# A change to a kernel

A Trainium2 kernel in raw Bass. Each change is traced through the code before it is run; then its result is given, and at the end why.

## The inputs

From the reference program:

~~~python
kernel_name = 'mk_flamingo_gated_d2_seqx_r4_6a0ac6'
~~~

The reference program's inputs, by name, type and shape:

~~~text
x: float32 [8, 512, 256]
ctx_1024: float32 [8, 512, 256]
mask_Bx1xS2_if1: int32 [8, 1, 512]
g_xattn: float32 [2]
g_ffn: float32 [2]
L0_xattn_wq: float32 [256, 256]
L0_xattn_bq: float32 [256]
L0_xattn_wk: float32 [256, 256]
L0_xattn_bk: float32 [256]
L0_xattn_wv: float32 [256, 256]
L0_xattn_bv: float32 [256]
L0_xattn_wo: float32 [256, 256]
L0_xattn_bo: float32 [256]
L0_ffn_wg: float32 [256, 8]
L0_ffn_fc1_w: float32 [8, 1024, 256]
L0_ffn_fc1_b: float32 [8, 1024]
L0_ffn_fc2_w: float32 [8, 1024, 256]
L0_ffn_fc2_b: float32 [8, 256]
L0_ffn_ln_gamma: float32 [256]
L0_ffn_ln_beta: float32 [256]
L1_xattn_q_map: float32 [256, 256]
L1_xattn_k_map: float32 [256, 256]
L1_xattn_v_map: float32 [256, 256]
L1_xattn_output_map: float32 [256, 256]
L1_ffn_weight: float32 [256, 256]
L1_ffn_bias: float32 [256]
~~~

## The kernel

This version passes the check below. Parts that the changes do not touch are left out, as marked.

~~~python
from contextlib import ExitStack
import concourse.bass as bass
from concourse import mybir
F32 = mybir.dt.float32
BF16 = mybir.dt.bfloat16
F32R = mybir.dt.float32r
I32 = mybir.dt.int32
U32 = mybir.dt.uint32
ACT = mybir.ActivationFunctionType
ALU = mybir.AluOpType
AX = mybir.AxisListType
ds = bass.ds
P = 128
B, SEQ, D = 8, 512, 256
TPB = SEQ // P
NT = B * TPB
N = B * SEQ
KD = D // P
H, DH = 16, 16
G, HG = 4, 4
# ... lines 21 to 34 left out
FP8_MAX = 448.0
# ... lines 36 to 39 left out
def need(e, sem, value):
    if not isinstance(value, int) or value > 0:
        e.wait_ge(sem, value)
def rounds(e, lag, lead=0):
    def run(body):
        first, last = (lag + 3) // 2, (B - lead) // 2
# ... lines 46 to 68 left out
class Chain:
    def __init__(self, sem, per=0):
        self.sem, self.per, self.base, self.k = sem, per, 0, 0
    def begin(self, i):
        self.i, self.k = i, 0
    def end(self):
        assert self.k == self.per, (self.sem, self.k, self.per)
    def did(self, ins):
        ins.then_inc(self.sem, 1)
        self.k += 1
        return self.k
    def wait(self, eng, k=None):
        k = self.k if k is None else k
        need(eng, self.sem, self.i * self.per + k)
def build(nc, a, out, stop=99):
    ctx = ExitStack()
    with ctx:
        S = Shared()
        S.nc, S.a, S.out, S.w = nc, a, out, {}
        S.sem = lambda name: ctx.enter_context(nc.semaphore(name))
        S.stage_sems, S.sems_ctx = [], ExitStack()
        S.gates = S.sem("gates")
        def sb(name, shape, dt=F32):
            return ctx.enter_context(nc.sbuf_tensor(name, shape, dt))
# ... lines 93 to 95 left out
        S.X = sb("X", [P, NT, D])
        S.BIG = sb("BIG", [P, NT, D])
        S.ident = sb("ident", [P, P])
        S.identb = sb("identb", [P, P], BF16)
        S.onesb = sb("onesb", [P, P], BF16)
        S.triu = sb("triu", [P, P], BF16)
        S.onesrow = sb("onesrow", [1, P])
        S.rank8 = sb("rank8", [P, E])
        S.half = sb("half", [P, TPB])
        S.tg = sb("tg", [P, 4])
        for w in ("wq0", "wk0", "wv0", "wo0", "wq1", "wk1", "wv1", "wo1"):
# ... lines 107 to 112 left out
        S.b1T = sb("b1T", [P, E * KF])
        S.idx = sb("idx", [P, 2, NT])
        S.gate = sb("gate", [P, 2, NT])
        S.logit = sb("logit", [P, NT, E])
        S.onehot = sb("onehot", [P, 2 * E, NT], BF16)
# ... lines 118 to 123 stand in the diff
        S.extra = [dram(f"extra{l}", (6, N), BF16) for l in range(2)]
        S.disp = dram("disp", (E * CAP + 2 * N, D))
        S.ybuf = dram("ybuf", (E * CAP + P, D))
        stages = [setup, project, lambda S: attention(S, 0), route, place, experts, combine,
                  lambda S: attention(S, 1), merge, quantise]
        for n, stage in enumerate(stages):
# ... lines 130 to 132 left out
def scope(S, n):
    ctx = ExitStack()
    nc = S.nc
    return (ctx, lambda name, shape, dt=F32: ctx.enter_context(nc.sbuf_tensor(f"{n}_{name}", shape, dt)),
            lambda name, shape, dt=F32: ctx.enter_context(nc.psum_tensor(f"{n}_{name}", shape, dt)),
# ... lines 138 to 142 left out
    for sem in S.stage_sems:
        e.sem_clear(sem)
    S.stage_sems = []
def setup(S):
    nc, a = S.nc, S.a
    ctx, sb, ps, sem = scope(S, "s")
    with ctx:
# ... lines 150 to 159 left out
        ld_raw, ld, ld_mask, ld_g = sem("ld_raw"), sem("ld"), sem("ld_mask"), sem("ld_g")
        id0, idd, tr, ev, vc, st = sem("id0"), sem("idd"), sem("tr"), sem("ev"), sem("vc"), sem("st")
        with nc.Block() as block:
            @block.sync
            def _(e):
# ... lines 165 to 171 left out
                for w, src in (("wq1", "L1_xattn_q_map"), ("wk1", "L1_xattn_k_map"),
                               ("wv1", "L1_xattn_v_map"), ("wo1", "L1_xattn_output_map"), ("wg", "L0_ffn_wg")):
                    e.dma_start(S.w[w][:, :, :], a[src].rearrange("(k p) o -> p k o", p=P)).then_inc(ld, 16)
                    n += 1
                for w, src in (("bq", "L0_xattn_bq"), ("bk", "L0_xattn_bk")):
                    e.dma_start(S.w[w][:, :], a[src].rearrange("(k p) -> p k", p=P)).then_inc(ld, 16)
# ... lines 178 to 190 left out
            def _(e):
                e.memset(S.ident[:, :], 0.0).then_inc(id0, 1)
                e.memset(S.onesb[:, :], 1.0).then_inc(id0, 1)
                e.memset(S.half[:, :], -0.5).then_inc(idd, 1)
                e.memset(S.onesrow[:, :], 1.0).then_inc(idd, 1)
                need(e, id0, 2)
                e.affine_select(out=S.ident[:, :], in_=S.ident[:, :], compare_op=ALU.not_equal, fill=1.0,
                                base=0, pattern=[[-1, P]], channel_multiplier=1).then_inc(idd, 1)
                e.affine_select(out=S.triu[:, :], in_=S.onesb[:, :], compare_op=ALU.is_ge, fill=0.0,
                                base=0, pattern=[[1, P]], channel_multiplier=-1).then_inc(idd, 1)
                e.iota(S.rank8[:, :], pattern=[[-1, E]], base=E, channel_multiplier=0,
                       allow_small_or_imprecise_dtypes=True).then_inc(idd, 1)
            @block.tensor
            def _(e):
                need(e, idd, 5)
                need(e, ld_raw, 80)
                for j in range(4):
                    for k in range(KD):
                        for t in range(KD):
                            e.transpose(pw[j][:, k, t, :], raw[j][:, t, k * P:(k + 1) * P], S.ident[:, :]).then_inc(tr, 1)
                e.transpose(pb[:, :], b1raw[:, :], S.ident[0:E * KF, 0:E * KF]).then_inc(tr, 1)
            @block.scalar
            def _(e):
                need(e, ld_g, 32)
                e.activation(S.tg[:, :], gl[:, :], ACT.Tanh).then_inc(ev, 1)
                for j, w in enumerate(("wq0", "wk0", "wv0", "wo0")):
                    need(e, tr, 4 * j + 4)
                    e.activation(S.w[w][:, :, :], pw[j][:, :, :, :], ACT.Copy).then_inc(ev, 1)
                need(e, tr, 17)
                e.activation(S.b1T[:, :], pb[:, :], ACT.Copy).then_inc(ev, 1)
            @block.vector
            def _(e):
                c = Chain(vc)
                c.begin(0)
                c.did(e.memset(mzero[:, :, :], 0.0))
                c.did(e.memset(mone[:, :, :], 1.0))
                need(e, ld_mask, 16)
                c.did(e.tensor_scalar(mf[:, 0, :], mi[:, :], 0.0, -1.0, ALU.not_equal, ALU.add))
                c.wait(e)
                c.did(e.tensor_scalar(mf[:, 1, :], mf[:, 0, :], 1.0e9, None, ALU.mult))
                c.wait(e)
                split3(e, c, mf[:, 1, :], mf[:, 2, :], mparts[:, 0, :], mparts[:, 1, :], mparts[:, 2, :])
                need(e, idd, 5)
                c.did(e.tensor_copy(S.identb[:, :], S.ident[:, :]))
# ... lines 235 to 242 left out
class Norm:
    def __init__(self, S, sb, sem, n="", sets=2):
        self.S, self.sets = S, sets
# ... lines 246 to 251 left out
    def stats(self, e, b, j, src):
        need(e, self.agg, b * TPB)
        gate(self.S, e)
        for t in range(TPB):
            e.bn_stats(self.stats6[:, t, :], src[:, t, :]).then_inc(self.stated, 1)
# ... lines 257 to 260 left out
    def power(self, e, b, j):
        need(e, self.agg, (b + 1) * TPB)
        gate(self.S, e)
        e.tensor_scalar(self.var[j][:, :], self.mv[j][:, :, 1], 1e-5, None, ALU.add).then_inc(self.vard, 1)
        need(e, self.vard, b + 1)
        e.tensor_tensor(self.rstd[j][:, :], self.var[j][:, :], self.S.half[:, :], ALU.pow).then_inc(self.powed, 1)
    def apply(self, e, b, j, src, dst):
        need(e, self.agg, (b + 1) * TPB)
        need(e, self.powed, b + 1)
        for t in range(TPB):
            e.tensor_scalar(dst[:, t, :], src[:, t, :], self.mv[j][:, t, 0:1], self.rstd[j][:, t:t + 1],
                            ALU.subtract, ALU.mult).then_inc(self.normed, 1)
    def wait(self, e, b):
        need(e, self.normed, (b + 1) * TPB)
# ... lines 275 to 281 left out
def project(S):
    nc, a = S.nc, S.a
    ctx, sb, ps, sem = scope(S, "p")
    with ctx:
# ... lines 286 to 293 left out
        jobs = ("k0", "k1", "q0")
        full = {j: sb(f"full_{j}", [P, KD, SEQ]) for j in jobs}
        rest = {j: sb(f"rest_{j}", [P, KD, SEQ]) for j in jobs}
        va = [sb(f"va{l}", [P, TPB, H, VW]) for l in range(2)]
        pT = [ps(f"pT{j}", [P, KD, SEQ]) for j in range(2)]
        pJ = [ps(f"pJ{j}", [P, KD, SEQ]) for j in range(2)]
# ... lines 300 to 302 left out
        vc = sem("vc")
        pj = {j: sem(f"pj_{j}") for j in ("k0", "k1", "q0", "v0", "v1")}
        stp = {j: sem(f"stp_{j}") for j in jobs}
        vev = [sem(f"vev{l}") for l in range(2)]
        kst = {j: sem(f"kst_{j}") for j in ("k0", "k1", "q0", "v0", "v1")}
        FULL, P0, REST, P1, P2 = KD, KD + 1, KD + 2, KD + 3, KD + 4
        dst = {"k0": S.ks[0], "k1": S.ks[1], "q0": S.qs[0]}
# ... lines 310 to 316 stand in the diff
            need(e, mke, b)
            e.dma_start(mi[:, :], a["mask_Bx1xS2_if1"][ds(b, 1), 0, :].broadcast_to([P, SEQ])).then_inc(ld_m, 16)
            need(e, ld_x, 16 * b)
            e.dma_start(S.X[:, ds(b * TPB, TPB), :], a["x"][ds(b, 1), :, :].rearrange("o (t p) c -> p (o t) c", p=P)).then_inc(ld_x, 16)
        def store(e, j, b):
            if isinstance(b, int) and b < 0:
                return
            if j[0] == "v":
                l = int(j[1])
                need(e, vev[l], b + 1)
                e.dma_start(S.vs[l][ds(b * SEQ, SEQ), :].rearrange("(t p) c -> p t c", p=P),
                            va[l][:, :, :, :].rearrange("p t h c -> p t (h c)")).then_inc(kst[j], 16)
            else:
                need(e, stp[j], b * P2 + P2)
                for s in range(3):
                    store_part(e, dst[j], (Q_PLACE if j[0] == "q" else K_PLACE)[s], b, parts[j][:, s, :, :], kst[j])
        with nc.Block() as block:
            @block.sync
            def _(e):
                load(e, 0)
                @loop3(e, B)
                def _(b, last):
                    if not last:
                        load(e, b + 1)
# ... lines 341 to 351 stand in the diff
                    for t in range(KD):
                        for k in range(KD):
                            for pw, px in PASSES:
                                last = e.matmul(out[:, t, :], w[j][pw][:, k, t * P:(t + 1) * P], src[px][:, k, :],
# ... lines 356 to 358 left out
                def values(j, b, src):
                    for t in range(TPB):
                        for k in range(KD):
                            for px, pw in PASSES:
                                last = e.matmul(pV[:, t, :], src[px][:, k, t * P:(t + 1) * P], w[j][pw][:, k, :],
# ... lines 364 to 392 left out
            def _(e):
                @loop(e, B)
                def _(b):
                    nb.power(e, b, 0)
            @block.scalar
            def _(e):
                e.activation(bq4[:, :], S.w["bq"][:, :], ACT.Copy, scale=0.25).then_inc(one, 1)
                need(e, one, 2)
                for n, j in enumerate(raw):
                    e.activation(w[j][HI], raw[j][:, :, :], ACT.Copy).then_inc(whi, 1)
# ... lines 403 to 420 left out
                def _(b, last):
# ... lines 422 to 438 left out
                    for t in range(KD):
                        e.activation(full["q0"][:, t, :], pJ[0][:, t, :], ACT.Identity, bias=bq4[:, t:t + 1],
                                     scale=0.25).then_inc(stp["q0"], 1)
# ... lines 442 to 445 left out
            def _(e):
# ... lines 447 to 469 left out
                def remainder(j, b, first):
# ... lines 471 to 473 left out
                    else:
                        need(e, stp[j], b * P2 + P1)
                        e.tensor_tensor(parts[j][:, 2, :, :], rest[j][:, :, :], parts[j][:, 1, :, :], ALU.subtract).then_inc(stp[j], 1)
                @loop3(e, B)
                def _(b, last):
# ... lines 479 to 482 left out
                    for t in range(KD):
                        e.scalar_tensor_tensor(out=full["k0"][:, t, :], in0=pJ[0][:, t, :], scalar=S.w["bk"][:, t:t + 1],
                                               in1=mb[:, :], op0=ALU.add, op1=ALU.mult).then_inc(stp["k0"], 1)
# ... lines 486 to 489 left out
                    e.tensor_tensor(va[0][:, :, :, 0:DH], pV.rearrange("p t (h c) -> p t h c", h=H),
                                    S.w["bv_b"][:, :].rearrange("p (o h c) -> p o h c", o=1, h=H).broadcast_to([P, TPB, H, DH]),
                                    ALU.add).then_inc(vev[0], 1)
# ... lines 493 to 496 left out
                    e.tensor_tensor(hT[LO][:, :, :], pT[1][:, :, :], hT[HI][:, :, :], ALU.subtract).then_inc(htl, 1)
# ... lines 498 to 507 left out
def attention(S, l):
    nc = S.nc
    ctx, sb, ps, sem = scope(S, f"a{l}")
    SLOTS = 2 * TPB
    NMAX = HG * TPB
    LOADS = 16 * 7
    with ctx:
# ... lines 515 to 518 left out
        nmax = [sb(f"nmax{g}", [P, NMAX]) for g in range(G)]
        nrest = sb("nrest", [P, NMAX])
        nparts = sb("nparts", [P, P], BF16)
        nT = sb("nT", [3 * NMAX, P], BF16)
        osb = sb("osb", [P, SEQ])
        rden = sb("rden", [P, TPB, HG])
        pring = [ps(f"pring{j}", [P, SEQ]) for j in range(3)]
        USES = [("scores", j) for j in range(6)] + ["maxima"] + [("scores", j) for j in range(6, 15)] + [
# ... lines 527 to 536 stand in the diff
        if l == 0:
            zeros, zeroed, cleared = sb("zeros", [P, ZROWS, D]), sem("zeroed"), sem("cleared", keep=True)
        clear, ld_v = sem("clear"), [sem(f"ld_v{g}", keep=True) for g in range(G)]
        ld = [sem(f"ld{g}") for g in range(G)]
        mrow = [sem(f"mrow{g}") for g in range(G)]
        maxed, reduced, cut, nturned, nout = (sem(x) for x in ("maxed", "reduced", "cut", "nturned", "nout"))
        scored, exped, summed, oout, turned, rec, normed = (
            sem(x) for x in ("scored", "exped", "summed", "oout", "turned", "rec", "normed"))
# ... lines 545 to 556 left out
        with nc.Block() as block:
            @block.sync
            def _(e):
                def load(b, g):
                    at = ds(b * SEQ, SEQ)
                    for block, n, q_at, k_at in RUNS:
                        for buf, src, place in ((q, S.qs[l], q_at), (k, S.ks[l], k_at)):
                            e.dma_start(buf[g][block * DH:(block + n) * DH, :, :],
                                        src[g * HG:(g + 1) * HG, place:place + n, :, at].rearrange("h s d t -> (s d) h t")
                                        ).then_inc(ld[g], 16)
                    e.dma_start(k[g][PARTS_ROWS:ALL_ROWS, :, :],
                                S.extra[l][:, at].rearrange("s (o t) -> s o t", o=1).broadcast_to([6, HG, SEQ])
                                ).then_inc(ld[g], 16)
                def maxima(b, g):
                    need(e, nout, b * G + g + 1)
                    for s in range(3):
                        e.dma_start(q[g][MAX_ROWS + s:MAX_ROWS + s + 1, :, :].rearrange("o h (t c) -> o (h t) c", c=P),
                                    nT[s * NMAX:(s + 1) * NMAX, :]).then_inc(mrow[g], 16)
# ... lines 575 to 593 left out
            def _(e):
# ... lines 595 to 599 left out
                def parts(b, g):
# ... lines 601 to 636 left out
            def _(e):
                def bank_free(b, g, first, last, use):
                    u = USES.index(use) - 3
                    while True:
# ... lines 641 to 647 left out
                        n, held = b * G + g, USES[u]
# ... lines 649 to 660 left out
                def max_product(b, g, j, out):
                    h, t = j // TPB, j % TPB
                    e.matmul(out[:, :], q[g][0:MAX_ROWS, h, t * P:(t + 1) * P], k[g][0:MAX_ROWS, h, :],
                             start=True, stop=True).then_inc(maxed, 1)
                def turn_maxima(b, g, early=False):
                    need(e, cut, 4 * (b * G + g) + 5)
                    e.transpose(pturn_n[early], nparts[:, :], S.identb[:, :]).then_inc(nturned, 1)
# ... lines 668 to 682 left out
                def scores(b, g, first, s):
# ... lines 684 to 692 left out
                def body(e, b, g, first, last):
# ... lines 694 to 699 left out
                    def max_ahead(j):
                        if more:
                            bank_free(b, g, first, last, ("scores", j))
                            max_product(b2, g2, j, bank(("scores", j)))
                    for p in range(SLOTS // 2):
# ... lines 705 to 710 left out
                        if p == 1 and not (last and g == G - 1):
                            bank_free(b, g, first, last, "maxima")
                            turn_maxima(*ahead(b, g, 1))
# ... lines 714 to 716 left out
                            turn_outputs(n - 1)
                        scores(b, g, first, 2 * p)
# ... lines 719 to 735 stand in the diff
                need(e, normed, B * G - 1)
                turn_outputs(B * G - 1)
            @block.scalar
            def _(e):
                def take_outputs(n):
                    need(e, summed, (n + 1) * TPB)
                    need(e, turned, n)
                    e.activation(osb[:, :], pout[:, :], ACT.Copy).then_inc(oout, 1)
# ... lines 744 to 753 left out
                groups(body)(e)
                take_outputs(B * G - 1)
# ... lines 756 to 768 stand in the diff
                    need(e, nturned, n + 1)
                    pb, pg = (b, g - 1) if g else (b - 1, G - 1)
                    need(e, mrow[pg], 48 * pb + 48)
                    e.tensor_copy(nT[:, :], pturn_n[early][0:3 * NMAX, :]).then_inc(nout, 1)
                def normalise(b, g):
# ... lines 774 to 776 left out
                    e.reciprocal(rden[:, :, :], turn[:, :, :, DH]).then_inc(rec, 1)
                    need(e, rec, n + 1)
                    e.tensor_tensor(S.BIG[:, ds(b * TPB, TPB), g * HG * DH:(g + 1) * HG * DH].rearrange("p t (h c) -> p t h c", c=DH),
                                    turn[:, :, :, 0:DH],
                                    rden[:, :, :].rearrange("p t (h o) -> p t h o", o=1).broadcast_to([P, TPB, HG, DH]),
                                    ALU.mult).then_inc(normed, 1)
                def body(e, b, g, first, last):
                    ahead2 = None if last and g >= G - 2 else ahead(b, g, 2)
                    if ahead2:
                        reduce(*ahead2, range(0, 6))
                    if not (last and g == G - 1):
                        take_maxima(*ahead(b, g, 1))
                    if ahead2:
                        reduce(*ahead2, range(6, 15))
                    if not first:
# ... lines 792 to 801 stand in the diff
    return ds(b * TPB, TPB)
def turn(e, S, out, src):
    for k in range(KD):
        for t in range(TPB):
            last = e.transpose(out[:, k, t * P:(t + 1) * P], src[:, t, k * P:(k + 1) * P], S.ident[:, :])
# ... lines 807 to 814 left out
def route(S):
    nc = S.nc
    ctx, sb, ps, sem = scope(S, "r")
    with ctx:
# ... lines 819 to 827 left out
        staged, tra, ate, yd, ybd, upd, kept, trh, hte, ld, lkept = (
            sem(x) for x in ("staged", "tra", "ate", "yd", "ybd", "upd", "kept", "trh", "hte", "ld", "lkept"))
        with nc.Block() as block:
            @block.tensor
            def _(e):
# ... lines 833 to 844 left out
                def logits(b):
                    need(e, hte, b + 1)
                    need(e, lkept, b)
                    apply_weight(e, pL, hT, S.w["wg"]).then_inc(ld, 1)
# ... lines 849 to 851 left out
                def _(i, j, k):
                    if inside(i + 1):
                        turn_attention(i + 1)
                    if inside(i - 2):
                        logits(i - 2)
                    if inside(i + 1):
                        output(i + 1)
                    if inside(i - 1):
                        turn_normed(i - 1)
# ... lines 861 to 883 left out
                def _(i, j, k):
                    if inside(i + 1):
                        take_attention(i + 1)
                    if inside(i + 2):
                        stage(i + 2)
                    if inside(i - 1):
                        keep(i - 1)
                        take_normed(i - 1)
            @block.gpsimd
            def _(e):
                @rounds(e, 0)
                def _(b, j, k):
                    nb.power(e, b, j)
# ... lines 897 to 917 left out
def place(S):
    nc = S.nc
    ctx, sb, ps, sem = scope(S, "l")
    SET = 2
    sem = lambda name, keep=True: S.sem(f"l_{name}")
    S.fc = ExpertWeights(S)
    with ctx:
# ... lines 925 to 928 left out
        sel, pos, keep, off, spare, t1, t2, t3, t4 = (sb(x, [P, 2, NT]) for x in (
# ... lines 930 to 936 left out
        mm, sp, vc, exd, chosen, scaled = (sem(x) for x in ("mm", "sp", "vc", "exd", "chosen", "scaled"))
# ... lines 938 to 940 left out
        with nc.Block() as block:
            @block.tensor
            def _(e):
                need(e, chosen, 1)
                flat = S.onehot[:, :, :].rearrange("p e t -> p (e t)")
                e.matmul(pC[:, :, :].rearrange("p e t -> p (e t)"), S.triu[:, :], flat, start=True, stop=True).then_inc(mm, 1)
                e.matmul(pT[:, :, :].rearrange("p e t -> p (e t)"), S.onesb[:, :], flat, start=True, stop=True).then_inc(mm, 1)
                for w in range(S.fc.GROUPS):
                    S.fc.turn_fc1(e, 0, 0, w)
            @block.sync
            def _(e):
                S.fc.load_fc1(e, 0)
                S.fc.load_fc2(e, 0)
                S.fc.load_fc1(e, 1)
                S.fc.load_fc2(e, 1)
            @block.scalar
            def _(e):
                need(e, vc, 2)
                e.activation(ex[:, :, :], less[:, :, :], ACT.Exp).then_inc(exd, 1)
                @loop(e, B // SET)
                def _(i):
                    for j in range(SET):
                        need(e, put[j], 16 * 2 * TPB * i)
                        gate(S, e)
                        e.activation(rows[j][:, :, :], S.BIG[:, ds((i * SET + j) * TPB, TPB), :], ACT.Copy).then_inc(copied[j], 1)
            @block.vector
            def _(e):
# ... lines 968 to 1013 left out
                src = tot
                for n, d in enumerate((1, 2, 4, 8, 16)):
# ... lines 1016 to 1019 left out
                    src = dst
# ... lines 1021 to 1059 left out
                def _(i):
                    for j in range(SET):
                        need(e, put[j], 16 * 2 * TPB * i)
                        e.tensor_copy(at[j][:, :, :], S.row_put[:, :, ds((i * SET + j) * TPB, TPB)]).then_inc(listed[j], 1)
                        if isinstance(i, int) and j == SET - 1:
                            work_ahead()
# ... lines 1066 to 1073 left out
                def _(i):
                    for j in range(SET):
                        need(e, copied[j], i + 1)
                        need(e, listed[j], i + 1)
                        gate(S, e)
                        for kk in range(2):
                            for t in range(TPB):
                                e.indirect_dma_start(S.disp[:, :], bass.IndirectOffsetOnAxis(ap=at[j][:, kk, t:t + 1], axis=0),
                                                     rows[j][:, t, :], None).then_inc(put[j], 16)
# ... lines 1083 to 1085 left out
    S.sems_ctx = ExitStack()
class ExpertWeights:
    GROUPS = 4
    def __init__(self, S):
        self.S, self.ctx = S, ExitStack()
        sb = lambda name, shape, dt=F32: self.ctx.enter_context(S.nc.sbuf_tensor(f"fc_{name}", shape, dt))
        parts = lambda name, shape: [sb(f"{name}_{p}", shape, F32R) for p in ("hi", "lo")]
# ... lines 1093 to 1096 left out
        self.ldw1, self.ldw2, self.trw, self.wte, self.w2e = (
            S.sem(f"fc_{x}") for x in ("ldw1", "ldw2", "trw", "wte", "w2e"))
# ... lines 1099 to 1129 left out
def experts(S):
    nc, a = S.nc, S.a
    ctx, sb, ps, sem = scope(S, "e")
    with ctx:
        parts = lambda name, shape: [sb(f"{name}_{p}", shape, F32R) for p in ("hi", "lo")]
# ... lines 1135 to 1153 left out
                def _(i):
                    body(e, i, False)
# ... lines 1156 to 1278 left out
            def _(e):
                def body(e, i, last):
                    for mi in range(2 * NCH):
                        m = i * 2 * NCH + mi
                        need(e, ye, m + 1)
                        e.dma_start(S.ybuf[ds(m * CHUNK, CHUNK), :].rearrange("(t p) d -> p t d", p=P), y[mi % 2][:, :, :]
                                    ).then_inc(yst[mi % 2], 16)
                pairs(body)(e)
                for j in range(2):
                    need(e, yst[j], 16 * NCH * (E // 2))
    fc.ctx.close()
def combine(S):
    nc = S.nc
    ctx, sb, ps, sem = scope(S, "c")
    with ctx:
# ... lines 1294 to 1302 left out
        parts = sb("parts", [P, 3, KD, SEQ], BF16)
# ... lines 1304 to 1309 left out
        with nc.Block() as block:
# ... lines 1311 to 1330 left out
                def _(i, j, k):
                    nb1.power(e, i, 0)
                    if inside(i + 2):
                        list_rows(i + 2, j, k + 1)
                        gather(j)
                    nb2.power(e, i, j)
            @block.vector
            def _(e):
                @rounds(e, 2)
                def _(i, j, k):
                    b = i
                    if inside(b):
# ... lines 1343 to 1355 left out
                        for t in range(TPB):
                            e.scalar_tensor_tensor(out=r[:, t, :], in0=acc[:, 1, t, :], scalar=nb1.mv[0][:, t, 0:1],
                                                   in1=S.w["gamma_b"][:, :], op0=ALU.subtract, op1=ALU.mult).then_inc(centred, 1)
# ... lines 1359 to 1361 left out
                    if inside(b):
                        need(e, centred, (b + 1) * TPB)
                        need(e, nb1.powed, b + 1)
                        for t in range(TPB):
                            e.scalar_tensor_tensor(out=x[:, t, :], in0=r[:, t, :], scalar=nb1.rstd[0][:, t:t + 1], in1=x[:, t, :],
                                                   op0=ALU.mult, op1=ALU.add).then_inc(upd, 1)
                    if inside(i - 2):
                        need(e, cutq, (i - 2) * P2 + P0)
                        e.tensor_tensor(rest[:, :, :], full[:, :, :], parts[:, 0, :, :], ALU.subtract).then_inc(cutq, 1)
# ... lines 1371 to 1373 left out
                    if inside(i - 2):
                        need(e, cutq, (i - 2) * P2 + P1)
                        e.tensor_tensor(parts[:, 2, :, :], rest[:, :, :], parts[:, 1, :, :], ALU.subtract).then_inc(cutq, 1)
            @block.tensor
            def _(e):
                @loop(e, B)
                def _(b):
                    nb2.wait(e, b)
                    need(e, hte, b)
                    turn(e, S, pH, hn).then_inc(trh, 1)
                    need(e, hte, b + 1)
                    need(e, cutq, (b - 1) * P2 + FULL)
                    for t in range(KD):
                        for k in range(KD):
                            last = e.matmul(pQ[:, t, :], S.w["wq1"][:, k, t * P:(t + 1) * P], hT[:, k, :],
                                            start=(k == 0), stop=(k == KD - 1))
                    last.then_inc(qd, 1)
            @block.scalar
            def _(e):
                @loop(e, B)
                def _(b):
                    need(e, trh, b + 1)
                    need(e, qd, b)
                    e.activation(hT[:, :, :], pH[:, :, :], ACT.Copy).then_inc(hte, 1)
                    need(e, qd, b + 1)
                    need(e, cutq, b * P2)
                    e.activation(full[:, :, :], pQ[:, :, :], ACT.Copy, scale=0.25).then_inc(cutq, 1)
                    need(e, cutq, b * P2 + FULL)
                    need(e, qst, 96 * b)
                    e.activation(parts[:, 0, :, :], full[:, :, :], ACT.Copy).then_inc(cutq, 1)
                    need(e, cutq, b * P2 + REST)
                    e.activation(parts[:, 1, :, :], rest[:, :, :], ACT.Copy).then_inc(cutq, 1)
            @block.sync
            def _(e):
                @loop(e, B)
                def _(b):
                    need(e, cutq, (b + 1) * P2)
# ... lines 1411 to 1416 stand in the diff
    with ctx:
        att = sb("att", [P, TPB, D])
        attT = sb("attT", [P, KD, SEQ])
        nb = Norm(S, sb, sem)
# ... lines 1421 to 1427 stand in the diff
                    need(e, staged, b + 1)
                    need(e, ate, b)
                    turn(e, S, pA, att).then_inc(tra, 1)
                turn_attention(0)
                @rounds(e, 0, 1)
                def _(b, j, k):
                    if inside(b + 1):
                        turn_attention(b + 1)
# ... lines 1436 to 1441 stand in the diff
                    need(e, tra, b)
                    gate(S, e)
                    e.activation(att[:, :, :], S.BIG[:, tiles(b), :], ACT.Copy).then_inc(staged, 1)
                stage(0)
                @rounds(e, 0, 1)
                def _(b, j, k):
                    need(e, tra, b + 1)
                    need(e, yd, b)
# ... lines 1450 to 1462 stand in the diff
                        x = S.X[:, tiles(i), :]
                        need(e, yd, i + 1)
                        e.scalar_tensor_tensor(out=x, in0=pY[:, :, :], scalar=S.tg[:, 1:2], in1=x, op0=ALU.mult,
                                               op1=ALU.add).then_inc(upd, 1)
                        need(e, upd, i + 1)
                        nb.stats(e, i, j, x)
                    if inside(i - 1):
                        b = i - 1
                        need(e, staged, b + 1)
                        nb.apply(e, b, 1 - j, S.X[:, tiles(b), :], S.BIG[:, tiles(b), :])
                        nb.wait(e, b)
                        e.tensor_reduce(S.amax[:, ds(b, 1)], S.BIG[:, tiles(b), :], AX.XY, ALU.max,
                                        apply_absolute_value=True).then_inc(maxed, 1)
# ... lines 1476 to 1511 stand in the diff
                        need(e, fin, i * 4 + 2 * j + 2)
                        e.dma_start(S.out[ds(i * 2 + j, 1), :, :].rearrange("o (t p) d -> p (o t) d", p=P),
                                    o[j][:, :, :]).then_inc(st[j], 16)
                for j in range(2):
# ... lines 1516 to 1522 stand in the diff
                    for j in range(2):
                        need(e, sc[j], i * ROUNDED + MASKED)
                        gate(S, e)
# ... lines 1526 to 1536 stand in the diff
                    e.activation(v[j][:, :, :], S.BIG[:, tiles(b), :], ACT.Copy, scale=scale[:, 0:1]).then_inc(sc[j], 1)
# ... lines 1538 to 1540 left out
                def _(b, j, i):
                    if inside(b):
                        need(e, trv, b + 1)
                        need(e, yd, b)
                        e.activation(vqT[:, :, :], pV[:, :, :], ACT.Copy).then_inc(vte, 1)
                    if inside(b + 2):
# ... lines 1547 to 1558 stand in the diff
                        b = i * 2 + j
                        need(e, sc[j], (i + 1) * ROUNDED)
                        need(e, vte, b)
                        for k in range(KD):
                            for t in range(TPB):
                                last = e.transpose(pV[:, k, t * P:(t + 1) * P], vq[j][:, t, k * P:(k + 1) * P], S.identb[:, :])
                        last.then_inc(trv, 1)
                        need(e, vte, b + 1)
                        need(e, fin, i * 4)
                        apply_weight(e, pY[j], vqT, wqT).then_inc(yd, 1)
            @block.vector
            def _(e):
# ... lines 1571 to 1578 stand in the diff
                c.did(e.reciprocal(rec[:, :], amc[:, :]))
                c.wait(e)
                c.did(e.tensor_scalar(scale[:, :], rec[:, :], FP8_MAX, None, ALU.mult))
# ... lines 1582 to 1598 stand in the diff
                def output(b, i, j):
                    need(e, yd, b + 1)
                    need(e, st[j], 16 * i)
                    need(e, fin, b * 2)
                    for t in range(TPB):
                        ins = e.scalar_tensor_tensor(out=t1[:, t, :], in0=pY[j][:, t, :], scalar=inv[:, 0:1],
                                                     in1=S.w["fb_b"][:, :], op0=ALU.mult, op1=ALU.add)
                    ins.then_inc(fin, 1)
                    need(e, fin, b * 2 + 1)
                    e.scalar_tensor_tensor(out=o[j][:, :, :], in0=t1[:, :, :], scalar=S.tg[:, 3:4],
                                           in1=S.X[:, tiles(b), :], op0=ALU.mult, op1=ALU.add).then_inc(fin, 1)
                exponents(0, 0)
                @rounds(e, 1, 1)
                def _(b, j, i):
                    if inside(b + 1):
                        exponents(i + j, 1 - j)
                    if inside(b):
                        need(e, sc[j], i * ROUNDED + ADDED)
                        need(e, trv, b)
                        e.tensor_tensor(big[j][:, :, :], v[j][:, :, :], m[j][:, :, :], ALU.add).then_inc(sc[j], 1)
                        need(e, sc[j], i * ROUNDED + MADE)
                        e.tensor_tensor(vq[j][:, :, :], big[j][:, :, :], m[j][:, :, :], ALU.subtract).then_inc(sc[j], 1)
                    if inside(b - 1):
                        output(b - 1, i + j - 1, 1 - j)
# ... lines 1623 to 1641 left out
~~~

## The check

Each version is built for the chip and then run in the instruction-level simulator with its race detector on. The run must end, and the outputs must be finite and agree with the reference within bounds. A version can fail by a data race, a semaphore race, a deadlock, NaN or inf, wrong values, a read of memory that it has not written, or a refusal by the build. The simulator fills memory that was never written with NaN and refuses most reads of bytes that still belong to an earlier tile.

## Change 1, to the kernel above

~~~diff
--- before.py
+++ after.py
@@ -118,6 +118,7 @@
         S.row_put = sb("row_put", [P, 2, NT], I32)
         S.row_get = sb("row_get", [P, 2, NT], I32)
         S.amax = sb("amax", [P, B])
+        S.wrscale = sb("wrscale", [P, 1])
         S.qs = [dram(f"qs{l}", (H, 3, DH, N), BF16) for l in range(2)]
         S.ks = [dram(f"ks{l}", (H, 3, DH, N), BF16) for l in range(2)]
         S.vs = [dram(f"vs{l}", (N, H * VW)) for l in range(2)]
@@ -310,7 +311,7 @@
         raw = {"k0": S.w["wk0"], "v0": S.w["wv0"], "k1": S.w["wk1"], "v1": S.w["wv1"], "q0": S.w["wq0"]}
         w = {j: [sb(f"w_{j}_{p}", [P, KD, D], F32R)[:, :, :] for p in ("hi", "lo")] for j in raw}
         whi, wlo = sem("whi"), sem("wlo")
-        parts = {j: sb(f"parts_{j}", [P, 3, KD, SEQ], BF16) for j in jobs}
+        parts = {j: sb(f"parts_{j}", [P, 3, KD, SEQ], BF16) for j in ("k0", "k1", "q0")}
         def load(e, b):
             need(e, trc, b)
             e.dma_start(cin[:, :, :], a["ctx_1024"][ds(b, 1), :, :].rearrange("o (t p) c -> p (o t) c", p=P)).then_inc(ld_c, 16)
@@ -341,11 +342,10 @@
                     for j, by in (("v0", 0), ("q0", 1), ("k0", 0), ("v1", 0), ("k1", 0)):
                         store(e, j, b - by)
                 store(e, "q0", B - 1)
-                for j in ("k0", "k1"):
-                    need(e, kst[j], 96 * B)
+                need(e, kst["k0"], 96 * B)
                 for j in ("v0", "v1"):
                     need(e, kst[j], 16 * B)
-                S.stored = [(kst["q0"], 96)]
+                S.stored = [(kst["q0"], 96), (kst["k1"], 96)]
             @block.tensor
             def _(e):
                 def product(j, b, src, out):
@@ -527,10 +527,11 @@
             "outputs", ("scores", 15)]
         assert len(USES) == NMAX + 2 and len(USES) % 3 == 0
         bank = lambda use: pring[USES.index(use) % 3]
-        early_bank = lambda j: pring[j % 2]
+        EARLY = [(0, j) for j in range(NMAX)] + [(1, j) for j in range(6)] + ["maxima"] + [
+            (1, j) for j in range(6, NMAX)]
         pturn = bank("outputs")[:, :].rearrange("p (t c) -> p t c", c=P)
         pturn_n = {early: ring[:, 0:P // 2].bitcast(BF16)[0:P, :]
-                   for early, ring in ((False, bank("maxima")), (True, pring[2]))}
+                   for early, ring in ((False, bank("maxima")), (True, pring[EARLY.index("maxima") % 3]))}
         pscore = [ps(f"pscore{j}", [P, 2, SEQ]) for j in range(2)]
         pout = ps("pout", [P, SEQ])
         ld_ones = [sem(f"ld_ones{g}") for g in range(G)]
@@ -719,17 +720,19 @@
                         max_ahead(4 * p + 3)
                         scores(b, g, first, 2 * p + 1)
                 need(e, clear, 1)
+                for u, use in enumerate(EARLY):
+                    if u >= 3:
+                        held = EARLY[u - 3]
+                        need(e, *((nout, 1) if held == "maxima" else (reduced, held[0] * NMAX + held[1] + 1)))
+                    if use == "maxima":
+                        turn_maxima(0, 0, early=True)
+                        continue
+                    g, j = use
+                    if j == 0:
+                        need(e, ld[g], LOADS)
+                    max_product(0, g, j, pring[u % 3])
                 for g in range(G):
-                    if g < 2:
-                        need(e, ld[g], LOADS)
                     need(e, ld_ones[g], 16)
-                    if g >= 2:
-                        continue
-                    for j in range(NMAX):
-                        need(e, reduced, g * NMAX + j - 1)
-                        max_product(0, g, j, early_bank(j))
-                    if g == 0:
-                        turn_maxima(0, 0, early=True)
                 groups(body)(e)
                 for t in (TPB - 2, TPB - 1):
                     values(B - 1, G - 1, t)
@@ -756,13 +759,13 @@
             @block.vector
             def _(e):
                 e.memset(pout[:, :], 0.0).then_inc(clear, 1)
-                def reduce(b, g, js, bank_of=lambda j: bank(("scores", j))):
+                def reduce(b, g, js, early=False):
                     n = b * G + g
                     for j in js:
                         if j == 0:
                             need(e, cut, 4 * n - 11)
                         need(e, maxed, n * NMAX + j + 1)
-                        e.tensor_reduce(nmax[g][:, j:j + 1], bank_of(j)[:, :], AX.X, ALU.max,
+                        e.tensor_reduce(nmax[g][:, j:j + 1], (pring[EARLY.index((g, j)) % 3] if early else bank(("scores", j)))[:, :], AX.X, ALU.max,
                                         negate=True).then_inc(reduced, 1)
                 def take_maxima(b, g, early=False):
                     n = b * G + g
@@ -792,10 +795,10 @@
                         normalise(*((b, g - 1) if g else (b - 1, G - 1)))
                     if ahead2:
                         reduce(*ahead2, range(15, NMAX))
-                reduce(0, 0, range(NMAX), early_bank)
-                reduce(0, 1, range(2), early_bank)
+                reduce(0, 0, range(NMAX), early=True)
+                reduce(0, 1, range(6), early=True)
                 take_maxima(0, 0, early=True)
-                reduce(0, 1, range(2, NMAX), early_bank)
+                reduce(0, 1, range(6, NMAX), early=True)
                 groups(body)(e)
                 normalise(B - 1, G - 1)
 def tiles(b):
@@ -1411,6 +1414,13 @@
                     for s in range(3):
                         store_part(e, S.qs[1], Q_PLACE[s], b, parts[:, s, :, :], qst)
                 S.stored = [(qst, 96)]
+EXP_BITS = 0x7F800000
+def mask_exponent(e, out, src):
+    return e.tensor_scalar(out.bitcast(I32), src.bitcast(I32), EXP_BITS, None, ALU.bitwise_and)
+def make_m(e, out, src):
+    return e.tensor_scalar(out, src, 2.0 ** -6, 1.5 * 2.0 ** 20, ALU.max, ALU.mult)
+def quantised_weight(S):
+    return S.w["wk0"][:, 0, :].bitcast(BF16).rearrange("p (k o) -> p k o", k=KD)
 def merge(S):
     nc = S.nc
     ctx, sb, ps, sem = scope(S, "m")
@@ -1421,7 +1431,18 @@
         pA = ps("pA", [P, KD, SEQ])
         pY = ps("pY", [P, TPB, D])
         staged, tra, ate, yd, upd, maxed = (sem(x) for x in ("staged", "tra", "ate", "yd", "upd", "maxed"))
+        w = S.w["wq0"]
+        wmax, wmaxg, wmaxc, wrec, wscale = (sb(x, [P, 1]) for x in ("wmax", "wmaxg", "wmaxc", "wrec", "wscale"))
+        wv, we, wm, wa = (sb(x, [P, KD, D]) for x in ("wv", "we", "wm", "wa"))
+        wq = sb("wq", [P, KD, D], BF16)
+        pW = ps("pW", [P, KD, D], BF16)
+        ldw, wred, wvc, wtr, wte = (sem(x) for x in ("ldw", "wred", "wvc", "wtr", "wte"))
+        W_STEPS = 10
         with nc.Block() as block:
+            @block.sync
+            def _(e):
+                e.dma_start(w[:, :, :], S.a["L1_ffn_weight"].rearrange("(t p) c -> p t c", p=P)).then_inc(ldw, 16)
+                need(e, ldw, 16)
             @block.tensor
             def _(e):
                 def turn_attention(b):
@@ -1436,6 +1457,11 @@
                     need(e, ate, b + 1)
                     need(e, upd, b)
                     apply_weight(e, pY, attT, S.w["wo1"]).then_inc(yd, 1)
+                need(e, wvc, W_STEPS)
+                for k in range(KD):
+                    for t in range(KD):
+                        last = e.transpose(pW[:, k, t * P:(t + 1) * P], wq[:, t, k * P:(k + 1) * P], S.identb[:, :])
+                last.then_inc(wtr, 1)
             @block.scalar
             def _(e):
                 def stage(b):
@@ -1450,13 +1476,39 @@
                     e.activation(attT[:, :, :], pA[:, :, :], ACT.Copy).then_inc(ate, 1)
                     if inside(b + 1):
                         stage(b + 1)
+                need(e, wtr, 1)
+                e.activation(quantised_weight(S), pW[:, :, :], ACT.Copy).then_inc(wte, 1)
             @block.gpsimd
             def _(e):
+                need(e, wvc, 1)
+                e.partition_all_reduce(wmaxg[:, :], wmax[:, :], P, bass.bass_isa.ReduceOp.max).then_inc(wred, 1)
                 @rounds(e, 0)
                 def _(b, j, k):
                     nb.power(e, b, j)
             @block.vector
             def _(e):
+                c = Chain(wvc)
+                c.begin(0)
+                need(e, ldw, 16)
+                c.did(e.tensor_reduce(wmax[:, :], w[:, :, :], AX.XY, ALU.max, apply_absolute_value=True))
+                need(e, wred, 1)
+                c.did(e.tensor_scalar(wmaxc[:, :], wmaxg[:, :], 1e-12, None, ALU.max))
+                c.wait(e)
+                c.did(e.reciprocal(wrec[:, :], wmaxc[:, :]))
+                c.wait(e)
+                c.did(e.tensor_scalar(wscale[:, :], wrec[:, :], FP8_MAX, None, ALU.mult))
+                c.wait(e)
+                c.did(e.reciprocal(S.wrscale[:, :], wscale[:, :]))
+                c.did(e.tensor_scalar(wv[:, :, :], w[:, :, :], wscale[:, 0:1], None, ALU.mult))
+                c.wait(e)
+                c.did(mask_exponent(e, we[:, :, :], wv[:, :, :]))
+                c.wait(e)
+                c.did(make_m(e, wm[:, :, :], we[:, :, :]))
+                c.wait(e)
+                c.did(e.tensor_tensor(wa[:, :, :], wv[:, :, :], wm[:, :, :], ALU.add))
+                c.wait(e)
+                c.did(e.tensor_tensor(wq[:, :, :], wa[:, :, :], wm[:, :, :], ALU.subtract))
+                assert c.k == W_STEPS
                 @rounds(e, 1)
                 def _(i, j, k):
                     if inside(i):
@@ -1476,36 +1528,27 @@
 def quantise(S):
     nc, a = S.nc, S.a
     ctx, sb, ps, sem = scope(S, "q")
-    EXP_BITS = 0x7F800000
     with ctx:
-        w = sb("w", [P, KD, D])
-        am, amg, amc, rec, scale, rscale = (sb(x, [P, 2]) for x in ("am", "amg", "amc", "rec", "scale", "rscale"))
+        am, amg, amc, rec, scale, rscale = (sb(x, [P, 1]) for x in ("am", "amg", "amc", "rec", "scale", "rscale"))
         inv = sb("inv", [P, 1])
         v = [sb(f"v{j}", [P, TPB, D]) for j in range(2)]
         m = [sb(f"m{j}", [P, TPB, D]) for j in range(2)]
         big = [sb(f"big{j}", [P, TPB, D]) for j in range(2)]
         vq = [sb(f"vq{j}", [P, TPB, D], BF16) for j in range(2)]
-        wq = sb("wq", [P, KD, D], BF16)
-        wqT = sb("wqT", [P, KD, D], BF16)
+        wqT = quantised_weight(S)
         vqT = sb("vqT", [P, KD, SEQ], BF16)
         t1 = sb("t1", [P, TPB, D])
         o = [sb(f"o{j}", [P, TPB, D]) for j in range(2)]
-        pW = ps("pW", [P, KD, D], BF16)
         pV = ps("pV", [P, KD, SEQ], BF16)
         pY = [ps(f"pY{j}", [P, TPB, D]) for j in range(2)]
-        ldw, vc, red, wsc, wtr, wte = (sem(x) for x in ("ldw", "vc", "red", "wsc", "wtr", "wte"))
+        vc, red = sem("vc"), sem("red")
         sc = [sem(f"sc{j}") for j in range(2)]
         trv, vte, yd, fin = sem("trv"), sem("vte"), sem("yd"), sem("fin")
         st = [sem(f"st{j}") for j in range(2)]
         SCALED, MASKED, ADDED, MADE, ROUNDED = 1, 2, 3, 4, 5
-        def mask_exponent(e, out, src):
-            return e.tensor_scalar(out.bitcast(I32), src.bitcast(I32), EXP_BITS, None, ALU.bitwise_and)
-        def make_m(e, out, src):
-            return e.tensor_scalar(out, src, 2.0 ** -6, 1.5 * 2.0 ** 20, ALU.max, ALU.mult)
         with nc.Block() as block:
             @block.sync
             def _(e):
-                e.dma_start(w[:, :, :], a["L1_ffn_weight"].rearrange("(t p) c -> p t c", p=P)).then_inc(ldw, 16)
                 @loop(e, B // 2)
                 def _(i):
                     for j in range(2):
@@ -1516,7 +1559,7 @@
                     need(e, st[j], 16 * (B // 2))
             @block.gpsimd
             def _(e):
-                need(e, vc, 2)
+                need(e, vc, 1)
                 e.partition_all_reduce(amg[:, :], am[:, :], P, bass.bass_isa.ReduceOp.max).then_inc(red, 1)
                 @loop(e, B // 2)
                 def _(i):
@@ -1526,11 +1569,7 @@
                         make_m(e, m[j][:, :, :], m[j][:, :, :]).then_inc(sc[j], 1)
             @block.scalar
             def _(e):
-                need(e, vc, 6)
-                e.activation(v[1][:, 0:KD, :], w[:, :, :], ACT.Copy, scale=scale[:, 1:2]).then_inc(wsc, 1)
-                need(e, wtr, 1)
-                e.activation(wqT[:, :, :], pW[:, :, :], ACT.Copy).then_inc(wte, 1)
-                need(e, wsc, 5)
+                need(e, vc, 4)
                 def scaled(b, i, j):
                     need(e, sc[j], i * ROUNDED)
                     gate(S, e)
@@ -1547,12 +1586,6 @@
                         scaled(b + 2, i + 1, j)
             @block.tensor
             def _(e):
-                need(e, wsc, 5)
-                for k in range(KD):
-                    for t in range(KD):
-                        last = e.transpose(pW[:, k, t * P:(t + 1) * P], wq[:, t, k * P:(k + 1) * P], S.identb[:, :])
-                last.then_inc(wtr, 1)
-                need(e, wte, 1)
                 @loop(e, B // 2)
                 def _(i):
                     for j in range(2):
@@ -1571,8 +1604,6 @@
                 c = Chain(vc)
                 c.begin(0)
                 c.did(e.tensor_reduce(am[:, 0:1], S.amax[:, :], AX.X, ALU.max))
-                need(e, ldw, 16)
-                c.did(e.tensor_reduce(am[:, 1:2], w[:, :, :], AX.XY, ALU.max, apply_absolute_value=True))
                 need(e, red, 1)
                 c.did(e.tensor_scalar(amc[:, :], amg[:, :], 1e-12, None, ALU.max))
                 c.wait(e)
@@ -1582,17 +1613,8 @@
                 c.wait(e)
                 c.did(e.reciprocal(rscale[:, :], scale[:, :]))
                 c.wait(e)
-                c.did(e.tensor_tensor(inv[:, :], rscale[:, 0:1], rscale[:, 1:2], ALU.mult))
-                need(e, wsc, 1)
-                mask_exponent(e, big[1][:, 0:KD, :], v[1][:, 0:KD, :]).then_inc(wsc, 1)
-                need(e, wsc, 2)
-                make_m(e, m[1][:, 0:KD, :], big[1][:, 0:KD, :]).then_inc(wsc, 1)
-                need(e, wsc, 3)
-                e.tensor_tensor(t1[:, 0:KD, :], v[1][:, 0:KD, :], m[1][:, 0:KD, :], ALU.add).then_inc(wsc, 1)
-                need(e, wsc, 4)
-                e.tensor_tensor(wq[:, :, :], t1[:, 0:KD, :], m[1][:, 0:KD, :], ALU.subtract).then_inc(wsc, 1)
-                c.wait(e)
-                need(e, wsc, 5)
+                c.did(e.tensor_tensor(inv[:, :], rscale[:, :], S.wrscale[:, :], ALU.mult))
+                c.wait(e)
                 def exponents(i, j):
                     need(e, sc[j], i * ROUNDED + SCALED)
                     mask_exponent(e, m[j][:, :, :], v[j][:, :, :]).then_inc(sc[j], 1)
~~~

### Trace

1. Hunks in order.
 - `build`: new SBUF buffer `S.wrscale` [P,1].
 - `project`, `parts`: the tuple `("k0","k1","q0")` equals `jobs`.
 - `project`, sync: the end wait on `kst["k1"]` goes; `S.stored` gains `(kst["k1"], 96)`.
 - `attention`: the early maxima use a three-bank ring given by `EARLY`; `pturn_n[True]` moves from `pring[2]` to `pring[EARLY.index("maxima") % 3]`.
 - `attention`, tensor: the early loop is rewritten; the `ld_ones` waits now follow all early products.
 - `attention`, vector: `reduce` takes `early`; the early split is 6 and 10 instead of 2 and 14.
 - Module level: `mask_exponent`, `make_m`, `quantised_weight` (a view of `wk0`).
 - `merge`: weight load into `wq0`, scale, rounding, transpose through `pW`, copy to the view; semaphores `ldw, wred, wvc, wtr, wte`.
 - `quantise`: all weight work is removed; scale columns shrink from 2 to 1; waits on `vc` are renumbered.

2. `parts` and `kst["k1"]`. The allocation order is k0, k1, q0 on both sides. The last k1 store is issued just before the last q0 store, and neither is now waited for in `project`. Can attention write over `parts_k1` while that DMA reads it? The passing code already leaves `parts_q0`, 3*2*512*2 = 6144 bytes higher, in flight. Below k1 stand at least 12288 (`full`) + 12288 (`rest`) + 20480 (`w`) + 6144 (`parts_k0`), plus `va` and undisplayed buffers. Attention holds q and k, exponent buffers and `zeros` with an unseen `ZROWS`. The lines that size both are left out, so this remains possible and unproven. The reader of `S.stored` is also left out.

3. Ring arithmetic. `EARLY` has 16 + 6 + 1 + 10 = 33 entries. `"maxima"` is index 22, bank 1. (0,0) is bank 0, (1,5) is index 21, bank 0; (1,6) is index 23, bank 2; (1,15) is index 32, bank 2. Tensor uses `pring[u % 3]` and vector `pring[EARLY.index((g, j)) % 3]`: the same list, so the banks agree.

4. Bank reuse. At u = 3 the wait is `reduced` >= 1, the release of (0,0). At u = 16, entry 13 gives `reduced` >= 14. At u = 22, entry 19 is (1,3), so `reduced` >= 20. At u = 25, entry 22 is maxima, so `nout` >= 1. At u = 32, entry 29 is (1,12), so `reduced` >= 29. Each is the exact previous user of the bank.

5. Is there a cycle around the early transpose? Vector reduces (0,0..15), (1,0..5), then waits `nturned` 1 in `take_maxima`. Tensor has issued (1,0..5) at u = 16 to 21 before the transpose at u = 22, which wants `reduced` 20 and `cut` 5. Vector reaches 22 before it waits. `cut` belongs to parts work whose lines are left out; it needs the group-0 maxima, ready at 16. Tensor issues u = 23 and 24 on `reduced` 21 and 22, then u = 25 on `nout` 1, given by vector before it wants (1,6). `need(e, mrow[pg], ...)` has value 0 at b = g = 0 and is skipped. No cycle.

6. Entry into the steady ring. The last early users are (1,13) in bank 0, (1,14) in bank 1, (1,15) in bank 2. Steady use 0 waits for `reduced` at a count of 32, above the 30 bank 0 needs and enough for bank 1 also, since tensor waits in queue order. Use 2 looks back to scores 15, a count of 32. The body of `bank_free` is partly left out; by its index arithmetic the new placement fits.

7. Operands of the early products. `max_product` reads `q[g][0:MAX_ROWS, h, ...]` and `k[g][0:MAX_ROWS, h, :]`. Which DMAs write those rows? `ld[g]` counts 7 DMAs: six runs of q and k blocks, and `k[g][PARTS_ROWS:ALL_ROWS]` from the six-row `S.extra`. For q, `maxima` writes three rows from `MAX_ROWS`. The 6 k rows from `PARTS_ROWS` pair with q rows; with three maxima rows ending at `ALL_ROWS`, `MAX_ROWS` is `PARTS_ROWS` + 3, and q rows `PARTS_ROWS` to `MAX_ROWS` need ones against the mask parts. No `ld` DMA writes those q rows; the one remaining writer is the DMA behind `ld_ones[g]`. The row constants and that DMA are left out, so this reading rests on the distinct names and the six-row count.

8. Is the ones load ordered before the products by anything else? Formerly `need(e, ld_ones[g], 16)` stood ahead of `max_product(0, g, j, ...)`. Now the 32 products wait on `clear`, `ld[g]`, `reduced`, `nout` and, behind the early transpose, `cut`, and only afterwards comes `for g in range(G): need(e, ld_ones[g], 16)`. `clear` comes from a vector memset of `pout`. `ld[g]` counts other DMAs, and the Trainium skill's DMA page says that completion is not FIFO per issuing engine and that only a DMA's full count, not a partial one, shows its data landed. So tensor reads of the ones rows of q[0] and q[1] are unordered against the DMA that writes them. If the load were late they would also be stale or NaN, but the missing order exists on every schedule. This applies in both attention calls.

9. `merge` chain. `wvc` counts: reduce 1, clamp 2, reciprocal 3, scale 4, `wrscale` 5, `wv` 6, mask 7, m 8, add 9, subtract 10, equal to `W_STEPS`. Vector waits `wred` 1; gpsimd gives it after `wvc` 1; the load is waited for by `ldw` 16. Tensor transposes after 10. No cycle. PSUM: `pA` 2 banks, `pY` 2, `pW` 1024 bytes in 1, so 5 of 8. Partition reduction on GpSimd touches only SBUF. `pW` is bf16 written by transpose and read by ScalarE, both allowed.

10. The view. `wk0[:, 0, :]` is 256 fp32, or 512 bf16, split into [2, 256]. Printed readers of `wk0` and `wq0` are in `project` only, well before. Its write in `merge` precedes `quantise` by a block end; details of that boundary are left out.

11. `quantise`. `vc`: reduce 1, clamp 2, reciprocal 3, scale 4, `rscale` 5, `inv` 6. Gpsimd waits 1, ScalarE waits 4 before reading `scale`, and `c.wait(e)` covers `inv`. The removed `wsc`, `wtr`, `wte` waits go with their producers. This closes.

12. Ranking. The ring, the merge chain and the renumbering hold. The moved `ld_ones` waits leave the early products reading q's ones rows unordered, met in the first attention and independent of timing. The k1 store overlap is a lesser possibility of the same kind, earlier in time but unproven. The forecast is a data race; the doubt is that `MAX_ROWS` itself is not printed.

Verdict before the run: it fails with a data race (chance of passing: 27 in 100).

### Result

The version failed with a data race.

~~~text
RaceCondition: Single-core race (core 0)
READ(a0_q0) without proper synchronization with prior op WRITE(a0_q0) that updates a0_ld_ones0 to 16, but this READ only waited on a0_ld_ones0 >= 0. The prior op is SDMA packets on HWDGE queue of SP (qSPDynamicHW) engines 0,1,2 (#215 on engine 0).
Prior Instruction I-1091 :  SP DMACopy out=[dt.bfloat16@a0_q0_set+196608:[[2048, 3], [512, 4], [1, 512]]] in=[dt.bfloat16@extra0_set+12288:[[4096, 3], [0, 4], [1, 512]]] queue=qSPDynamicHW mode=Copy oob_is_err=True cce_op=AluOpType.bypass single_packet=False ant_dge_precooked=True  update:S[a0_ld_ones0]+=16
Current Instruction I-1593 :  PE Matmult wait:S[a0_ld0]>=112 out=[dt.float32@a0_pring0_set:[[512, 128], [1, 512]]] in=[dt.bfloat16@a0_k0_set:[[2048, 99], [1, 512]], dt.bfloat16@a0_q0_set:[[2048, 99], [1, 128]]] start_tensor_calc=True stop_tensor_calc=True tile_size=(128, 128) tile_position=(0, 0)  update:S[a0_maxed]++1
~~~

## Trying a fix

Steps 7 and 8 found this fault: the SP DMACopy I-1091, three rows of `extra0` into `a0_q0`, raises `a0_ld_ones0` to 16, while PE Matmult I-1593 reads 99 rows of `a0_q0` after waiting only for `a0_ld0` >= 112. The wait must stand before each group's first early product.

~~~diff
--- before.py
+++ after.py
@@ -731,6 +731,7 @@
                     if j == 0:
                         need(e, ld[g], LOADS)
+                        need(e, ld_ones[g], 16)
                     max_product(0, g, j, pring[u % 3])
-                for g in range(G):
+                for g in range(2, G):
                     need(e, ld_ones[g], 16)
                 groups(body)(e)
~~~

Groups 0 and 1 now wait for `ld_ones[g]` at 16 before their first early product, as the passing kernel did, and groups 2 and 3 keep their wait before `groups(body)`. No semaphore count changes and the ring order stays. The remaining risk is a second fault hidden so far: the unwaited `k1` store from `project`, whose buffer attention may overwrite, or something in `merge` or `quantise`. A pass is somewhat more likely than not. Chance of passing: 66 in 100.

The patched version passed the check.

The pass confirms the cure: groups 0 and 1 again wait for their own ones load before their first early product, though the patched version was not run on a chip. It gives up only the overlap of that load with those products; the three-bank ring and the `merge` and `quantise` parts stay. The pass shows no further fault in the version as a whole, and no hunk was tested alone.

## Why change 1 failed

The Trainium skill's DMA page gives the rule: a DMA's data counts as landed at its own full semaphore count. Before the change, each early group waited on its own `ld_ones[g]` ahead of its products.

The same page says that an increment lands after every earlier write from its SDMA engine. By its rule for k, the six-row load counted in `ld` would use engines 0 to 5, three of which carry the ones load. If the ones load is issued earlier, a chip may already be ordered. That issue order is not printed, so harm on a chip is unclear.

The trace in hindsight. Steps 7 and 8 decided it. The message confirms what step 7 inferred about left-out lines: the product reads three rows of q that the ones DMA writes.

One sentence of step 10 is false as written: "Printed readers of `wk0` and `wq0` are in `project` only". In the changed kernel `merge` also reads `wq0` through `w`, and `quantise` reads the `wk0` view through `wqT`; the finding is unaffected.

Steps 2, 5 and 6 leaned on left-out lines. The patched version keeps the `kst["k1"]` change and the new ring and passes, which settles those doubts for the simulator. Step 8's extension to the second attention call was not reached in the failing run.

To carry over. When early work is moved or merged into a new loop, list every semaphore that guarded its operand rows before, and check that each wait, or another wait that orders the same writes, still precedes the first read, since one DMA's semaphore need not cover another's rows.
